# A change to a kernel

A Trainium2 kernel in raw Bass. Each change is traced through the code before it is run; then its result is given, and at the end why.

## The inputs

From the reference program:

~~~python
kernel_name = 'mk_early_fusion_d2_tok_img768_r4_f1f5f2'
~~~

The reference program's inputs, by name, type and shape:

~~~text
x: float32 [16, 3, 96, 96]
txt: float32 [16, 512, 192]
L0_tok_ln_w: float32 [3, 96, 96]
L0_tok_ln_b: float32 [3, 96, 96]
L0_tok_conv_w: float32 [3, 3, 1, 1]
L0_tok_conv_b: float32 [3]
L0_tok_proj_w: float32 [192, 768]
L0_tok_proj_b: float32 [192]
L0_tok_pos_emb: float32 [1, 36, 192]
L0_attn_W_qkv: float32 [192, 576]
L0_attn_W_proj: float32 [192, 192]
L0_attn_b_proj: float32 [192]
L0_attn_proj_mat: float32 [44, 16]
L0_ffn_Wqk: float32 [192, 384]
L0_ffn_bqk: float32 [384]
L0_ffn_Wv: float32 [3, 192, 64]
L0_ffn_bv: float32 [3, 64]
L0_ffn_conv_w: float32 [64, 1, 3]
L0_ffn_conv_b: float32 [64]
L0_ffn_glob: float32 [4, 64]
L0_ffn_pos_bias: float32 [64, 64]
L0_ffn_Wg1: float32 [192, 32]
L0_ffn_bg1: float32 [32]
L0_ffn_Wg2: float32 [32, 3]
L0_ffn_bg2: float32 [3]
L0_ffn_Wp: float32 [192, 192]
L0_ffn_bp: float32 [192]
L1_attn_wq: float32 [192, 192]
L1_attn_bq: float32 [192]
L1_attn_wk: float32 [192, 192]
L1_attn_bk: float32 [192]
L1_attn_wv: float32 [192, 192]
L1_attn_bv: float32 [192]
L1_attn_wo: float32 [192, 192]
L1_attn_bo: float32 [192]
L1_attn_th1_w: float32 [12, 12]
L1_attn_th1_b: float32 [12]
L1_attn_th2_w: float32 [12, 12]
L1_attn_th2_b: float32 [12]
L1_ffn_Ws: float32 [192, 9]
L1_ffn_bs: float32 [9]
L1_ffn_W1: float32 [9, 192, 768]
L1_ffn_b1: float32 [9, 768]
L1_ffn_W2: float32 [9, 768, 192]
L1_ffn_b2: float32 [9, 192]
~~~

## The kernel

This version passes the check below. Parts that the changes do not touch are left out, as marked.

~~~python
from contextlib import ExitStack
import concourse.bass as bass
from concourse import mybir
from concourse.alu_op_type import AluOpType as ALU
ACT = mybir.ActivationFunctionType
AX = mybir.AxisListType
F32, I32, U32 = mybir.dt.float32, mybir.dt.int32, mybir.dt.uint32
B = 16
IMG, PATCH, CH = 96, 16, 3
SIDE = IMG // PATCH
NPATCH = SIDE * SIDE
PIX = CH * PATCH * PATCH
NTXT = 512
N = NPATCH + NTXT
R = 110
T = 5
NP = R * T
LAST = N - R * (T - 1)
D = 192
C = 96
KC = D // C
H = 12
HD = D // H
M = 44
# ... lines 25 to 32 left out
SLOT_TILES = (B * N + E1 * (SL - 1)) // SL
NEG = -1.0e30
QT = 10
QG = 9
NG = 5
GQ = QT * QG
NTILE = NP // QT
QL = NTILE - NG * QG
QH = QT // 2
HQ = H * QH
MR = 64 + HQ + 1
SB = 3
PC = 64
NC = D // PC
HG = H // 4
QB = (4, 6, 0)
KB = 2
# ... lines 50 to 55 stand in the diff
    def __init__(self, nc, name, per, primed=False):
        self.sem, self.per, self.first = nc.alloc_semaphore(name), per, int(primed)
    def prime(self, eng):
        eng.sem_inc(self.sem, self.per)
    def now(self, turn, k):
        return turn * self.per + (self.first * self.per + k)
    def before(self, turn, k):
        assert self.first and k >= 1
        return turn * self.per + k
class Count:
    def __init__(self, nc, name, first=0):
        self.sem, self.first = nc.alloc_semaphore(name), first
    def prime(self, eng):
        eng.sem_inc(self.sem, self.first)
    def at(self, base, k):
# ... lines 71 to 88 left out
def setup(k, A):
# ... lines 90 to 92 left out
    k.ident = nc.alloc_sbuf_tensor("ident", [128, 128], F32)
# ... lines 94 to 96 left out
    k.PS = nc.alloc_psum_tensor("PS", [128, 8, 512], F32)
def early_weights(k, pf_ctx, ga_ctx):
    nc = k.nc
    def sb(ctx, name, shape):
        return ctx.enter_context(nc.sbuf_tensor("w_" + name, shape, F32, side="right"))
# ... lines 102 to 104 left out
    ga.wv = sb(ga_ctx, "ga_wv", [C + 1, KC, D])
    ga.wg1 = sb(ga_ctx, "ga_wg1", [C + 1, KC, HID])
    ga.wg2 = sb(ga_ctx, "ga_wg2", [PC + HID, 2 * E0])
# ... lines 108 to 114 left out
    pf.own34 = sb(pf_ctx, "pf_own34", [2 * M, 2 * (HD + 1)])
    pf.epsrow = sb(pf_ctx, "pf_epsrow", [2 * M + 1, 2 * M])
    pf.eps = sb(pf_ctx, "pf_eps", [128, 1])
def late_weights(k, ctx):
    nc = k.nc
    def sb(name, shape):
        return ctx.enter_context(nc.sbuf_tensor("w_" + name, shape, F32))
    k.th = Core()
    th = k.th
    th.wq = sb("th_wq", [C + 1, KC, NC, PC])
    th.wk = sb("th_wk", [C + 1, KC, D])
    th.wv = sb("th_wv", [C + 1, KC, D])
# ... lines 127 to 129 left out
    th.b1 = sb("th_b1", [MR, 1])
    th.one = sb("th_one", [128, 2])
    th.mix = sb("th_mix", [MR, H, QH])
def text(k, eng, A, images, landed):
# ... lines 134 to 137 left out
    for t in range(1, T):
        n0 = t * R - NPATCH
        eng.dma_start(k.X[0:rows(t), b0 * T + t:b1 * T:T, :], txt[n0:n0 + rows(t)]).then_inc(landed, 16)
def patch_tokens(k, A):
    nc, X, PS = k.nc, k.X, k.PS
    KP = PIX // 128
# ... lines 144 to 146 left out
    with ExitStack() as ctx:
        def sb(name, shape):
            return ctx.enter_context(nc.sbuf_tensor("tk_" + name, shape, F32))
        feat = sb("feat", [C, HM])
        wqk = sb("wqk", [C, KC, 2 * D])
        wT = sb("wT", [C, 2, KC, NC, 2 * PC])
        own = sb("own", [2 * M, 2])
        projT = sb("projT", [128, KP, D])
        weff = sb("weff", [128, KP, D])
        cw = sb("cw", [128, CH * CH])
        cb = sb("cb", [128, CH])
        cbw = sb("cbw", [128, KP, W3])
# ... lines 159 to 165 left out
        xT = sb("xT", [128, 2, KP, W3])
# ... lines 167 to 174 left out
        def sem(name):
            return nc.alloc_semaphore("tk_" + name)
# ... lines 177 to 179 left out
        step, offset, biased, posted = sem("step"), sem("offset"), sem("biased"), sem("posted")
# ... lines 181 to 185 left out
        HC, PAIRS, HV = H // KC, H // 2, HD + 1
        PW = 2 * M + 1
        pieces = A["L0_attn_W_qkv"].rearrange("(c p) n -> p c n", p=PC)
        pf = k.pf
        with nc.Block() as block:
            def take_turned(act, g):
# ... lines 192 to 195 left out
                act.activation(xT[:, g % 2].rearrange("p (a q) n -> p a (q n)", a=2), PS[:, bank:bank + 2, 0:KP // 2 * W3], ACT.Copy) \
# ... lines 197 to 201 left out
            def product(pe, g):
# ... lines 203 to 205 left out
                for q in range(KP):
                    ins = pe.matmul(PS[0:W3, 4 + g % 2, 0:D], xT[:, g % 2, q, :], weff[:, q, :], start=q == 0, stop=q == KP - 1)
                ins.then_inc(prod, 1)
            @block.sync
            def _(sp):
                sp.dma_start(wqk[:], chunked(A["L0_attn_W_qkv"])[:, :, 0:2 * D]).then_inc(wqk_in, 16)
                sp.wait_ge(ez, 1)
                for h in range(HC):
                    sp.dma_start(feat[h * HD:(h + 1) * HD, h * M:(h + 1) * M], A["attn_proj_matT"]).then_inc(feat_in, 16)
# ... lines 215 to 226 left out
                for a in range(2):
                    sp.dma_start(pf.wK[a * PC:(a + 1) * PC, :, HM:HM + D], pieces[:, :, (1 + a) * D:(2 + a) * D]).then_inc(pf_in, 16)
                    sp.dma_start(pf.wQ[a * PC:(a + 1) * PC, :, HM:HM + C], pieces[:, :, a * C:(a + 1) * C]).then_inc(pf_in, 16)
# ... lines 230 to 237 left out
            def _(act):
# ... lines 239 to 249 left out
                for q in range(2):
                    w, sign = ((pf.wQ, 0.5), (pf.wK, -0.5))[q]
                    for a in range(2):
                        act.wait_ge(folded, 2 * q + a + 1)
                        s = slice(a * PC, (a + 1) * PC)
                        act.activation(w[s, :, 0:HM], PS[s, 3 * a:3 * a + 3, 0:HM], ACT.Copy, scale=sign).then_inc(folded_in, 1)
# ... lines 256 to 265 left out
            def _(pool):
# ... lines 267 to 269 left out
                pool.memset(k.ident[:], 0.0).then_inc(filled, 1)
# ... lines 271 to 300 left out
            def _(dve):
# ... lines 302 to 342 left out
                ins.then_inc(offset, 1)
# ... lines 344 to 360 left out
            def _(pe):
# ... lines 362 to 383 left out
                for g in range(NG3):
# ... lines 385 to 394 left out
                    else:
                        pe.wait_ge(offset, 1)
# ... lines 397 to 400 left out
class Norm:
# ... lines 402 to 404 left out
        def sb(n, shape):
            return ctx.enter_context(nc.sbuf_tensor(name + n, shape, F32))
# ... lines 407 to 411 left out
        self.xT = sb("xT", [C + 1, KC, NP])
# ... lines 413 to 439 left out
    def pe(self, pe, b):
        PS, ident = self.k.PS, self.k.ident
        for t in range(T):
            pe.wait_ge(self.xn_ready.sem, self.xn_ready.now(b, t + 1))
            for c in range(KC):
                bank, at = (c, t * R) if t < T - 1 else (2, c * R)
# ... lines 446 to 448 left out
    def act(self, act, b):
        PS, W = self.k.PS, (T - 1) * R
        for c in range(KC):
            act.wait_ge(self.turned.sem, self.turned.now(b, c + 1))
            act.activation(self.xT[0:C, c, 0:W], PS[0:C, c, 0:W], ACT.Copy).then_inc(self.xT_ready.sem, 1)
# ... lines 454 to 456 left out
def kin(c):
    return C + 1 if c == KC - 1 else C
def performer(k, A):
    nc, X, PS, ident = k.nc, k.X, k.PS, k.ident
    EPS, HC, PAIRS = 1e-4, H // KC, H // 2
    HALF = 0.125 ** 0.5
    NT = B * T
# ... lines 464 to 471 left out
    with ExitStack() as ctx:
        def sb(name, shape):
            return ctx.enter_context(nc.sbuf_tensor("pf_" + name, shape, F32))
# ... lines 475 to 479 left out
        xT = sb("xT", [128, 3, NC, NP])
# ... lines 481 to 503 left out
        def sem(name):
            return nc.alloc_semaphore("pf_" + name)
# ... lines 506 to 516 left out
        filled, ready, gm, gsub, gexp = (sem(n) for n in ("filled", "ready", "gm", "gsub", "gexp"))
# ... lines 518 to 532 left out
        with nc.Block() as block:
            @block.sync
            def _(sp):
# ... lines 536 to 551 left out
                for e in range(E0):
                    sp.dma_start(ga.wv[0:C, :, e * HD0:(e + 1) * HD0], chunked(A["L0_ffn_Wv"][e])).then_inc(ga_in, 16)
                    sp.dma_start(ga.wv[C:C + 1, KC - 1, e * HD0:(e + 1) * HD0], row(A["L0_ffn_bv"][e])).then_inc(ga_in, 16)
                sp.dma_start(ga.wg1[0:C], chunked(A["L0_ffn_Wg1"])).then_inc(ga_in, 16)
                sp.dma_start(ga.wg1[C:C + 1, KC - 1, :], row(A["L0_ffn_bg1"])).then_inc(ga_in, 16)
                for i in range(2):
                    e = slice(i * E0, (i + 1) * E0)
                    sp.dma_start(ga.wg2[i * PC:i * PC + HID, e], A["L0_ffn_Wg2"]).then_inc(ga_in, 16)
# ... lines 560 to 565 left out
                for b in range(B):
# ... lines 567 to 569 left out
                    sp.dma_start(spill[b], xT[0:PC, b % 3].rearrange("p c n -> p (c n)")).then_inc(spilled[b % 3], 16)
# ... lines 571 to 779 left out
            def _(act):
                def take(u):
                    if u < NT:
# ... lines 783 to 787 left out
                        act.activation(xT[:, slot(u), :, cols(u)], PS[:, XB + u % 2, 0:NC * R].rearrange("p (c n) -> p c n", c=NC),
                                       ACT.Copy).then_inc(xT_in, 1)
                def keys(u):
# ... lines 791 to 800 left out
                    act.activation(sq[:, u % 4, :], PS[0:R, p, HM:HM + D], ACT.Square, scale=HALF).then_inc(ksq, 1)
# ... lines 802 to 809 left out
                for s in range(KSTEPS):
                    u0, u1 = 2 * s, 2 * s + 1
                    for b in images_at(s, LAG - 2):
                        act.wait_ge(warg, b + 1)
                        act.activation(w[:, b], w[:, b], ACT.Exp, scale=-1.0).then_inc(wexp, 1)
# ... lines 815 to 829 left out
                act.activation(scale[:], scale[:], ACT.Exp).then_inc(gexp, 1)
                def square(u):
# ... lines 832 to 835 left out
                    act.activation(sq[:, u % 4, :].rearrange("p (a n) -> p a n", a=2), PS[0:R, p:p + 2, HM:HM + C], ACT.Square,
                                   scale=HALF).then_inc(qsq, 1)
                def raise_queries(u):
                    act.wait_ge(qsub, u + 1)
                    act.activation(f[:, u % 4, :], f[:, u % 4, :], ACT.Exp).then_inc(qexp, 1)
# ... lines 841 to 970 left out
def gated_attention(k, A):
    nc, X, PS, ident = k.nc, k.X, k.PS, k.ident
    SCALE = HD0 ** -0.5
    HALF = NP // 2
# ... lines 975 to 980 left out
    with ExitStack() as ctx:
        def sb(name, shape):
            return ctx.enter_context(nc.sbuf_tensor("ga_" + name, shape, F32))
        wqk, wv, wg1, wg2, wpa, wpb, cw, cb = (k.ga.wqk, k.ga.wv, k.ga.wg1, k.ga.wg2, k.ga.wpa, k.ga.wpb, k.ga.cw, k.ga.cb)
# ... lines 985 to 988 left out
        blank, drawn, mixed, th_in = (nc.alloc_semaphore("ga_" + n) for n in ("blank", "drawn", "mixed", "th_in"))
# ... lines 990 to 995 left out
        xT = sb("xT", [C + 1, 2, KC, NP])
# ... lines 997 to 1015 left out
        P = sb("P", [R, 4, 2, NP])
# ... lines 1017 to 1019 left out
        def sem(name):
            return nc.alloc_semaphore("ga_" + name)
        ready = sem("ready")
# ... lines 1023 to 1043 left out
        def scores(n, u):
            t = place(n)[1]
            at = 512 * bank_of(n, u)
# ... lines 1047 to 1065 left out
        count = 0
# ... lines 1067 to 1090 left out
        with nc.Block() as block:
            @block.sync
            def _(sp):
                for c in range(NC):
                    sp.dma_start(th.wq[0:C, :, c, :], chunked(A["attn1_wqT"])[:, :, c * PC:(c + 1) * PC]).then_inc(th_in, 16)
                    sp.dma_start(th.wq[C:C + 1, KC - 1, c, :], row(A["L1_attn_bq"])[:, c * PC:(c + 1) * PC]).then_inc(th_in, 16)
# ... lines 1097 to 1107 left out
                for h in range(H):
                    for s in range(2):
                        p = s * 64 + h * QH
                        sp.dma_start(th2[p:p + QH, :], A["attn1_th2_wT"][h:h + 1].broadcast_to([QH, H])).then_inc(th_in, 16)
                        sp.dma_start(th.b1[p:p + QH, :], row(A["L1_attn_th1_b"])[:, h:h + 1].broadcast_to([QH, 1])).then_inc(th_in, 16)
                for h in range(H - 4, H):
                    sp.dma_start(th.wo[h % 4 * 32:h % 4 * 32 + HD, 1, :], A["attn1_woT"][h * HD:(h + 1) * HD, :]).then_inc(th_in, 16)
                sp.dma_start(th.wo[:, 0, :], A["attn1_woT"][0:128, :]).then_inc(th_in, 16)
                for s in range(2):
                    sp.dma_start(th2[s * 64 + HQ:s * 64 + HQ + 1, :], row(A["L1_attn_th2_b"])).then_inc(th_in, 16)
                sp.dma_start(th.wo[HD:HD + 1, 1, :], row(A["L1_attn_bo"])).then_inc(th_in, 16)
                sp.wait_ge(th_in, NTH)
            @block.gpsimd
            def _(pool):
# ... lines 1122 to 1126 left out
                def convolve(p, i, part):
# ... lines 1128 to 1131 left out
                    if part == 0:
# ... lines 1133 to 1139 left out
                        pool.tensor_scalar(side[:, 0], src[:, 0:N], cw[:, 0:1], None, ALU.mult).then_inc(convd, 1)
# ... lines 1141 to 1147 left out
                pool.memset(xT[C:C + 1], 1.0).then_inc(ready, 1)
                pool.wait_ge(ready, 1)
                power(0)
                pool.wait_ge(powed, 1)
                pool.memset(q01[:, :, :, 0:1], 0.0).then_inc(ready, 1)
                pool.wait_ge(ready, 2)
                pool.memset(q01[:, :, :, N + 1:NP + 2], 0.0).then_inc(ready, 1)
                pool.wait_ge(ready, 3)
                pool.memset(qc[:, :, :, N:NP], 0.0).then_inc(ready, 1)
                pool.wait_ge(ready, 4)
                pool.memset(q2[:, :, N:NP], 0.0).then_inc(ready, 1)
                pool.wait_ge(ready, 5)
                pool.wait_ge(xn_in, 2 * T)
                pool.memset(g1[HID:PC], 0.0).then_inc(ready, 1)
                pool.wait_ge(ready, 6)
                pool.memset(g1[HID:HID + 1], 1.0).then_inc(ready, 1)
                pool.wait_ge(ready, 7)
                pool.memset(c2[HD0:HD0 + 1], 1.0).then_inc(ready, 1)
                pool.wait_ge(ready, 8)
# ... lines 1167 to 1172 left out
                pool.affine_select(out=d3[:, 0:H, :], in_=d3[:, 0:H, :], compare_op=ALU.not_equal, fill=1.0, base=0,
                                   pattern=[[-QH, H], [-1, QH]], channel_multiplier=1).then_inc(drawn, 1)
# ... lines 1175 to 1177 left out
                pool.affine_select(out=d3[:, 0:H, :], in_=d3[:, 0:H, :], compare_op=ALU.not_equal, fill=1.0, base=-64,
                                   pattern=[[-QH, H], [-1, QH]], channel_multiplier=1).then_inc(drawn, 1)
                pool.wait_ge(drawn, 5)
                for s in range(2):
                    pool.affine_select(out=d3[:, H, :], in_=d3[:, H, :], compare_op=ALU.not_equal, fill=float(N),
                                       base=-(64 * s + HQ), pattern=[[0, QH]], channel_multiplier=1).then_inc(drawn, 1)
# ... lines 1184 to 1200 left out
            def _(dve):
# ... lines 1202 to 1224 left out
                def take(n, piece):
# ... lines 1226 to 1229 left out
                    if kind == "E":
# ... lines 1231 to 1236 left out
                        dve.tensor_copy(k2[half, p % 2, j * HALF:j * HALF + nn], PS[HD0:128, bank, 0:nn]).then_inc(taken[m % 2], 1)
# ... lines 1238 to 1249 left out
                def gates_first(p):
# ... lines 1251 to 1253 left out
                    def done(ins, at):
                        ins.then_inc(gate, 1)
                        dve.wait_ge(gate, base + at)
# ... lines 1257 to 1265 left out
                def gates_last(p):
# ... lines 1267 to 1269 left out
                    def done(ins, at):
                        ins.then_inc(gate, 1)
                        dve.wait_ge(gate, base + at)
# ... lines 1273 to 1353 left out
            def _(act):
                def take(n, piece):
# ... lines 1356 to 1364 left out
                    if kind == "X":
                        tiles = 2 if j < 2 else 1
                        at = 2 * j * R
# ... lines 1368 to 1388 left out
                for n in range(FIRST, END):
                    s, p = n % STEP, n // STEP
                    ps = pieces(n)
                    if s == 9 and p + 1 < PAIRS:
                        wait_taken(act, (p + 1, ("L", 0, 0)))
                        act.activation(ge[:], gd[:], ACT.Exp).then_inc(gexp, 1)
                    for u in range(2):
                        m = n - TURN
                        if 0 <= m < NS:
# ... lines 1398 to 1402 left out
                            act.activation(PT[:, m % 2, u, 0:tiles, :], PS[0:R, TB, 0:tiles * R].rearrange("p (t n) -> p t n", n=R),
                                           ACT.Copy).then_inc(turned_in, 1)
# ... lines 1405 to 1415 left out
                    if s == 10 and p + 1 < PAIRS:
                        act.wait_ge(gate, 15 * (p + 1) + 8)
                        act.activation(ge[:], gd[:], ACT.Exp).then_inc(gexp, 1)
                    if late(n):
# ... lines 1420 to 1422 left out
                        act.activation(PT[0:LAST, m % 2, :, T - 1, :], PS[0:LAST, MISC[i % 2], 0:2 * R]
                                       .rearrange("p (u n) -> p u n", u=2), ACT.Copy).then_inc(taken[i % 2], 1)
            @block.tensor
            def _(pe):
# ... lines 1427 to 1430 left out
                def give(n, piece):
# ... lines 1432 to 1435 left out
                    at = slice(j * HALF, (j + 1) * HALF)
                    tiles = range(2 * j, min(2 * j + 2, T))
                    def half(wc, rows_out):
                        for c in range(KC):
                            ins = pe.matmul(PS[0:rows_out, bank, 0:HALF], wc(c), xT[0:kin(c), i, c, at], start=c == 0, stop=c == KC - 1)
                        return ins
                    if kind == "X":
                        for t in tiles:
                            q = 2 * T * p + T * i + t
                            pe.wait_ge(xn_in, q + 1)
                            for c in range(KC):
                                x0 = ((t - 2 * j) * KC + c) * R
                                ins = pe.transpose(PS[0:C, bank, x0:x0 + R], xn[:, q % 4, c * C:(c + 1) * C], ident[0:R, 0:R])
                    else:
# ... lines 1450 to 1452 left out
                        pe.wait_ge(ready, 1)
                        if kind == "H":
                            for c in range(KC):
                                for q in range(4):
                                    ins = pe.matmul(PS[q * HID:(q + 1) * HID, bank, 0:HALF], wg1[0:kin(c), c, :],
                                                    xT[0:kin(c), q // 2, c, q % 2 * HALF:(q % 2 + 1) * HALF], start=c == 0, stop=c == KC - 1)
                        elif kind == "Q":
                            ins = half(lambda c: wqk[0:kin(c), c, 0:128], 128)
                        elif kind == "K":
                            ins = half(lambda c: wqk[0:kin(c), c, 128:256], 128)
                        elif kind == "E":
                            ins = half(lambda c: wqk[0:kin(c), c, 256:384], 128)
                        elif kind == "L":
                            pe.wait_ge(ready, 7)
# ... lines 1467 to 1470 left out
                        else:
                            for t in tiles:
                                for c in range(KC):
                                    ins = pe.matmul(PS[0:R, bank, (t - 2 * j) * D:(t - 2 * j + 1) * D], xT[0:kin(c), i, c, t * R:(t + 1) * R],
                                                    wv[0:kin(c), c, :], start=c == 0, stop=c == KC - 1)
                    ins.then_inc(given[m % 2], 1)
                def turn(m, u):
# ... lines 1478 to 1481 left out
                    for kt in range(min(t + 1, 4)):
                        ins = pe.transpose(PS[0:R, TB, kt * R:(kt + 1) * R], P[:, m % 4, u, kt * R:(kt + 1) * R], ident[0:R, 0:R])
                    ins.then_inc(turned, 1)
                def turn_late(m, i):
                    bank = begin(i)
                    for u in range(2):
                        ins = pe.transpose(PS[0:LAST, bank, u * R:(u + 1) * R], P[:, m % 4, u, (T - 1) * R:N], ident[0:R, 0:R])
                    ins.then_inc(given[i % 2], 1)
                def produce(m, i):
# ... lines 1491 to 1493 left out
                    pe.wait_ge(ready, 8)
# ... lines 1495 to 1498 left out
                def score_pair(n):
                    p, t, kind = place(n)
                    s, d, nk = p % 2, t * R, keys(t)
                    if n == 0:
                        pe.wait_ge(ready, 5)
# ... lines 1504 to 1519 left out
                    lo, hi = slice(0, HD0), slice(HD0, 128)
# ... lines 1521 to 1526 left out
                    for a, b in ((0, min(nk, 512)), (512, nk)):
                        if a < b:
                            for u in range(2):
                                at = 512 * bank_of(n, u)
                                ins = pe.matmul(flat[0:R, at + a:at + b], qs[u], ks[u][:, a:b], start=True, stop=True)
# ... lines 1532 to 1551 left out
                def stream(count):
                    for _ in range(count):
                        pe.matmul(PS[:, VB, 0:2 * D], ident[0:C, :], wqk[0:C, 0, :], start=True, stop=True)
                stream(6)
                for n in range(FIRST, END):
                    ps = pieces(n)
                    for u in range(2):
                        if 0 <= n - TURN < NS:
                            turn(n - TURN, u)
                        if n == TURN:
                            stream(1 + u)
                        if FIRST <= n < FIRST + 3 and u == 1:
                            stream(1)
# ... lines 1565 to 1572 left out
                    if spare(n):
                        i = number[n, "spare"]
                        bank = begin(i)
                        pe.matmul(PS[:, bank, 0:D], ident[0:C, :], wqk[0:C, 0, 0:D], start=True, stop=True).then_inc(given[i % 2], 1)
                        pe.matmul(PS[:, bank, D:2 * D], ident[0:C, :], wqk[0:C, 0, D:2 * D], start=True, stop=True).then_inc(taken[i % 2], 1)
                    if 0 <= n + 1 < NS:
                        score_pair(n + 1)
                    if n in (0, 1):
                        stream(1)
                    if 0 <= n - GIVE < NS:
# ... lines 1583 to 1589 stand in the diff
    SLOTS = {3: (("Y03", -1),), 8: (("Y4", -1), ("Xb", 1)), 13: (("Xa", 1),), 17: (("Ra", -1),), 22: (("Rb", -1),),
             26: (("Q0", 1),), 31: (("Q1", 1),), 35: (("Q2", 1),), 40: (("K01", 1), ("La", -1)),
             44: (("K2", 1), ("Lb", -1), ("V4", 1)), 54: (("V03", 1),)}
    wq, wk, wv, wo, ws, th1, b1, one, mix = (k.th.wq, k.th.wk, k.th.wv, k.th.wo, k.th.ws, k.th.th1, k.th.b1, k.th.one, k.th.mix)
    with ExitStack() as ctx:
        def sb(name, shape):
            return ctx.enter_context(nc.sbuf_tensor("th_" + name, shape, F32))
        st = sb("st", [R, 2, T, 6])
        mv = sb("mv", [R, 2, T, 2])
# ... lines 1599 to 1620 stand in the diff
        largest, bias, recip, scaled = sem("largest"), sem("bias"), sem("recip"), sem("scaled")
        qg_in, score, prob, mixed, p2_in, pv, summed = (sem(n) for n in
                                                        ("qg_in", "score", "prob", "mixed", "p2_in", "pv", "summed"))
        spread = sem("spread")
        done = {x: sem(x + "_done") for x in "YXRQKVL"}
        taken = {x: sem(x + "_taken") for x in "YXRQKVL"}
        saved, kept, expert_in, cleared, fetched = (sem(n) for n in ("saved", "kept", "expert_in", "cleared", "fetched"))
        saved_last = sem("saved_last")
        SAVE = 16 * 2 * T
# ... lines 1630 to 1632 left out
        def count(part, im):
# ... lines 1634 to 1638 left out
        for b, i, n in STEPS:
            if 0 <= n + SB < NT:
                tile_at[n + SB] = len(uses)
                uses.append([("T", n + SB)])
# ... lines 1643 to 1650 left out
        def wait_bank(eng, u):
            for part, m in uses[u - SB] if u >= SB else ():
# ... lines 1653 to 1656 left out
                else:
                    eng.wait_ge(taken[part[0]], count(part, m))
                    if part[0] == "Q":
                        eng.wait_ge(spread, count(part, m))
        def save(eng, im, a, landed):
            rows_of = tokens[im * N:(im + 1) * N].rearrange("n (c a d) -> n c a d", c=NC, a=2)
# ... lines 1663 to 1665 left out
        with nc.Block() as block:
            @block.sync
            def _(sp):
                for a in range(2):
                    sp.dma_start(wz[a * PC:(a + 1) * PC], A["L1_ffn_W1"][0].rearrange("(c p) n -> p c n", c=NC)).then_inc(expert_in, 16)
                for f in range(FC):
                    sp.dma_start(bz[:, f:f + 1], A["L1_ffn_b1"][0, f * 128:(f + 1) * 128].rearrange("(p a) -> p a", a=1)).then_inc(expert_in, 16)
                sp.wait_ge(ready, 5)
                for n0, n in ((0, R), (R, SL - R)):
                    sp.dma_start(tokens[B * N + n0:B * N + n0 + n], v[0:n, 1].rearrange("p t h d -> p (t h d)")[:, 0:2 * D]).then_inc(cleared, 16)
                for im in range(B):
# ... lines 1677 to 1679 left out
                    sp.wait_ge(taken["R"], count("Rb", im))
                    if im == 2:
                        sp.wait_ge(kept, 16 * 2)
                        for a in range(2):
                            for b in range(2):
                                xt = turned[b].rearrange("(c p) n -> p c n", p=PC)
                                sp.dma_start(xz[a * PC:(a + 1) * PC, b], xt[:, :, a * HALF:(a + 1) * HALF]).then_inc(fetched, 16)
                    sp.dma_start(turned[im].rearrange("(c p) n -> p c n", c=KC), rT[0:C]).then_inc(kept, 16)
                sp.wait_ge(saved, SAVE * B - 16 * T)
                sp.wait_ge(expert_in, 16 * (2 + FC))
                sp.wait_ge(fetched, 16 * 4)
# ... lines 1691 to 1697 stand in the diff
                pool.wait_ge(powed, 1)
                for i, (a, x) in enumerate(((rT[C:C + 1], 1.0), (qg[:], 0.0), (P[:], 0.0), (v[:], 0.0))):
                    pool.memset(a, x).then_inc(ready, 1)
                    pool.wait_ge(ready, i + 2)
                for b, i, n in STEPS:
                    m = n + SB + 1
                    if is_tile(m):
                        im, at = m // NTILE, m % NTILE * QT
                        if at == 0:
                            pool.wait_ge(taken["Q"], count("Q2", im))
                            pool.wait_ge(spread, count("Q2", im))
                        if m >= SB:
                            pool.wait_ge(score, m - SB + 1)
                        for s in range(2):
                            ins = pool.tensor_tensor(qg[:, m % SB, :, 64 * s:64 * s + HQ].rearrange("p c (h n) -> p c h n", n=QH),
                                                     qT[:, im % 2, :, at + s * QH:at + (s + 1) * QH].unsqueeze(2)
                                                     .broadcast_to([128, NC, H, QH]),
                                                     th1[:].unsqueeze(3).broadcast_to([128, NC, H, QH]), ALU.mult)
# ... lines 1716 to 1726 left out
            def _(dve):
# ... lines 1728 to 1744 left out
                def next_norm(im, i):
                    if i <= T:
                        stat_of(im, 0, i)
                    if i == 6:
                        dve.wait_ge(powed, im + 1)
                        if im:
                            dve.wait_ge(done["X"], count("Xa", im - 1))
                        if im >= 3:
                            dve.wait_ge(done["R"], count("Rb", im - 3))
# ... lines 1754 to 1758 left out
                def last_norm(im, i):
                    if 9 <= i <= 9 + T:
                        if i == 9:
                            dve.wait_ge(taken["Y"], count("Y4", im))
                        stat_of(im, 1, i - 9)
                    if i == 15:
                        dve.wait_ge(rpowed, im + 1)
                        if im + 2 < B:
                            dve.wait_ge(done["X"], count("Xa", im + 2))
                        else:
                            dve.wait_ge(done["R"], count("Rb", im - 1))
# ... lines 1770 to 1777 left out
                def take(part, im, u):
                    bank = 2 * (u % SB)
                    dve.wait_ge(done[part[0]], count(part, im))
# ... lines 1781 to 1786 left out
                    elif part[0] == "Q":
                        if im >= 2:
                            dve.wait_ge(qg_in, (im - 1) * NTILE)
                        for s in range(2):
                            ins = dve.tensor_copy(qT[s * PC:(s + 1) * PC, im % 2, int(part[1]), 0:HALF], PS[0:PC, bank, 0:HALF])
                    elif part[0] == "K":
                        if im >= 2:
                            dve.wait_ge(score, (im - 1) * NTILE)
                        if im >= 2:
                            dve.wait_ge(done["L"], count("La" if part == "K01" else "Lb", im - 2))
                        if part == "K01":
                            ins = dve.tensor_copy(kT[:, im % 2, 0:2], PS[:, bank:bank + 2, 0:HK])
                        else:
                            ins = dve.tensor_copy(kT[:, im % 2, 2], PS[:, bank, 0:HK])
                    else:
                        t0, t1 = (0, 3) if part == "La" else (3, T)
# ... lines 1803 to 1808 stand in the diff
                        m = n + 2
                        p, bank = m % SB, 2 * (tile_at[m] % SB)
                        dve.wait_ge(score, m + 1)
                        dve.tensor_reduce(nmx[:, p:p + 1], PS[0:MR, bank:bank + 2, 0:HK], AX.XY, ALU.max, negate=True) \
                           .then_inc(largest, 1)
                        dve.wait_ge(largest, m + 1)
                        dve.tensor_scalar(nb[:, p:p + 1], nmx[:, p:p + 1], b1[:, 0:1], b1[:, 0:1], ALU.subtract, ALU.add) \
                           .then_inc(bias, 1)
                    if before:
# ... lines 1818 to 1820 left out
                    if is_tile(n + 1):
                        m = n + 1
                        p = m % SB
# ... lines 1824 to 1826 left out
                        if m >= SB:
                            dve.wait_ge(mixed, m - SB + 1)
                        dve.tensor_scalar(mixn[:, p], mix[:], rs[:, p:p + 1], None, ALU.mult).then_inc(scaled, 1)
                    if before and is_tile(n - 1) and before[1] in ENDS:
                        bb, g = before[0], ENDS.index(before[1])
                        nq = GQ if g < NG else QL * QT
                        dve.wait_ge(pv, bb * GROUPS + g + 1)
                        if bb:
                            dve.wait_ge(done["Y"], count("Y4", bb - 1))
                        bank = 2 * (values_at[before] % SB)
                        dve.tensor_tensor(oT[:, :, g * GQ:g * GQ + nq], PS[:, bank, 0:2 * nq].rearrange("p (g n) -> p g n", g=2),
                                          one[:].unsqueeze(2).broadcast_to([128, 2, nq]), ALU.add).then_inc(summed, 1)
# ... lines 1839 to 1844 left out
            def _(act):
                def spread_queries(part, im, u):
                    act.wait_ge(done["Q"], count(part, im))
                    if im >= 2:
                        act.wait_ge(qg_in, (im - 1) * NTILE)
                    for s in range(2):
                        ins = act.activation(qT[s * PC:(s + 1) * PC, im % 2, int(part[1]), HALF:NP],
                                             PS[PC:2 * PC, 2 * (u % SB) + 1, 0:HALF], ACT.Copy)
                    ins.then_inc(spread, 1)
                def take(part, im, u):
                    bank = 2 * (u % SB)
                    act.wait_ge(done[part[0]], count(part, im))
                    if part[0] == "V":
                        if im == 0:
                            act.wait_ge(ready, 5)
                        if im == 1:
                            act.wait_ge(cleared, 32)
                        if im >= 2:
# ... lines 1863 to 1871 stand in the diff
                        to = xT if part[0] == "X" else rT
                        if part == "Xb" and im:
                            act.wait_ge(done["V"], count("V03", im - 1))
                        if part == "Ra" and im:
                            act.wait_ge(done["L"], count("Lb", im - 1))
                            act.wait_ge(kept, 16 * im)
                        if part[1] == "a":
                            ins = act.activation(to[0:C, :, 0:W], PS[0:C, bank:bank + 2, 0:W], ACT.Copy)
                        else:
                            ins = act.activation(to[0:C, :, W:NP], PS[0:C, bank + 1, 0:KC * R].rearrange("p (c n) -> p c n", c=KC),
                                                 ACT.Copy)
                    ins.then_inc(taken[part[0]], 1)
                for b, i, n in STEPS:
                    if is_tile(n):
                        g = min(n % NTILE // QG, NG)
                        at = n % NTILE - g * QG
                        act.wait_ge(mixed, n + 1)
# ... lines 1889 to 1895 stand in the diff
                    for m in filter(is_tile, ahead):
                        p, bank = m % SB, 2 * (tile_at[m] % SB)
# ... lines 1898 to 1904 stand in the diff
                            take(part, im, item_at[b, i])
                        if part[0] == "Q":
                            spread_queries(part, im, item_at[b, i])
            @block.tensor
            def _(pe):
                def turn(bank, part, im):
                    if part[0] == "X":
                        pe.wait_ge(xn_in, T * im + (1 if part == "Xb" else T))
                    elif part == "Ra":
                        pe.wait_ge(ra_in, im + 1)
                    else:
                        pe.wait_ge(rn_in, im + 1)
                    for t in range(T - 1) if part[1] == "a" else (T - 1,):
                        for c in range(KC):
# ... lines 1919 to 1924 stand in the diff
                        ins = turn(bank, part, im)
                    elif part[0] == "Y":
                        pe.wait_ge(summed, (im + 1) * GROUPS)
                        for t in range(4) if part == "Y03" else (4,):
                            to = PS[0:R, bank + t // 2 % 2, t % 2 * D:(t % 2 + 1) * D]
                            for c in range(2):
                                ins = pe.matmul(to, oT[:, c, t * R:(t + 1) * R], wo[:, c, :], start=c == 0, stop=c == 1)
                    elif part[0] == "Q":
                        c = int(part[1])
                        pe.wait_ge(taken["X"], count("Xa", im))
                        for ci in range(KC):
                            for a in range(2):
                                ins = pe.matmul(PS[a * PC:(a + 1) * PC, bank + a, 0:HALF], wq[0:kin(ci), ci, c],
                                                xT[0:kin(ci), ci, a * HALF:(a + 1) * HALF], start=ci == 0, stop=ci == KC - 1)
                    elif part[0] == "K":
                        for c in ((0, 1) if part == "K01" else (2,)):
                            for ci in range(KC):
                                for a in range(2):
                                    ins = pe.matmul(PS[a * PC:(a + 1) * PC, bank + c % 2, 0:HK], wk[0:kin(ci), ci, c * PC:(c + 1) * PC],
# ... lines 1944 to 1953 stand in the diff
                        for t in range(3) if part == "La" else range(3, T):
                            for c in range(KC):
# ... lines 1956 to 1966 stand in the diff
                        p = n % SB
# ... lines 1968 to 1978 stand in the diff
                        p, bank, im = m % SB, 2 * (tile_at[m] % SB), m // NTILE
                        pe.wait_ge(qg_in, m + 1)
                        if m % NTILE == 0:
                            pe.wait_ge(taken["K"], count("K2", im))
                        wait_bank(pe, tile_at[m])
# ... lines 1984 to 1991 stand in the diff
                        for part, im in items(b, i):
                            if b == B and part in TAIL:
                                pe.wait_ge(p2_in, NT)
                                stream(TAIL[part])
                            product(part, im, item_at[b, i])
                    if is_tile(n) and i in ENDS:
                        g = ENDS.index(i)
                        nq = GQ if g < NG else QL * QT
                        pe.wait_ge(p2_in, n + 1)
                        if g == 0:
                            pe.wait_ge(taken["V"], count("V03", b))
                        wait_bank(pe, values_at[b, i])
                        bank = 2 * (values_at[b, i] % SB)
                        for hg in range(HG):
                            for t in range(T):
                                for j in range(4):
                                    if hg < 2:
                                        h, at, c = 2 * j + hg, (2 * j + hg) * 32 - hg * HD, 0
# ... lines 2010 to 2016 stand in the diff
def experts(k, A, out, late):
    nc, X, PS, ident = k.nc, k.X, k.PS, k.ident
    NT, HT, HALF = B * T, B * T // 2, NP // 2
    JT = -(-B * N // SL)
    tokens = nc.dram_tensor("ex_tokens", (B * N + SL, 2 * D), F32, kind="Internal").ap()
    result = out.rearrange("b n d -> (b n) d")
    turned = nc.dram_tensor("ex_turned", (B, D, NP), F32, kind="Internal").ap()
    with ExitStack() as ctx:
        def sb(name, shape, dt=F32, side="left"):
            return ctx.enter_context(nc.sbuf_tensor("ex_" + name, shape, dt, side=side))
# ... lines 2027 to 2029 left out
        x = sb("x", [128, 2, NC, HALF], side="right")
# ... lines 2031 to 2043 left out
        cx = sb("cx", [SL, AHEAD, NC, 2 * PC])
# ... lines 2045 to 2049 left out
        def sem(name):
            return nc.alloc_semaphore("ex_" + name)
        with ExitStack() as first:
            def tmp(name, shape, dt=F32):
                return first.enter_context(nc.sbuf_tensor("ez_" + name, shape, dt))
            h = tmp("h", [128, FC, NP])
# ... lines 2056 to 2067 left out
            count = tmp("count", [R, E1])
# ... lines 2069 to 2098 left out
            with nc.Block() as block:
                @block.sync
                def _(sp):
                    def fetch(b):
                        xt = turned[b].rearrange("(c p) n -> p c n", p=PC)
                        for a in range(2):
                            sp.dma_start(x[a * PC:(a + 1) * PC, b % 2], xt[:, :, a * HALF:(a + 1) * HALF]).then_inc(x_in[b % 2], 16)
# ... lines 2106 to 2109 left out
                    for b in range(B):
# ... lines 2111 to 2114 left out
                        at = result[b * N:(b + 1) * N]
                        sp.dma_start(at[0:N - LAST].rearrange("(t r) d -> r t d", r=R), X[:, b * T:b * T + T - 1, :]).then_inc(kept, 16)
                        sp.dma_start(at[N - LAST:N], X[0:LAST, b * T + T - 1, :]).then_inc(kept, 16)
# ... lines 2118 to 2132 left out
                def _(act):
                    act.wait_ge(routed, 2)
                    act.activation(e[:], e[:], ACT.Exp).then_inc(exped, 1)
                    for b in range(B):
                        for f in range(FC):
# ... lines 2138 to 2141 left out
                            act.activation(h[:, f, :].rearrange("p (a n) -> p a n", a=2), PS[:, bank:bank + 2, 0:HALF],
# ... lines 2143 to 2148 left out
                        for i in firsts:
                            for a in range(2):
                                act.dma_start(w1[a * PC:(a + 1) * PC, i].rearrange("p c f n -> p c (f n)"),
# ... lines 2152 to 2155 left out
                    for j in range(NS):
# ... lines 2157 to 2159 left out
                        act.activation(cxT[:, j % 2].rearrange("p c n -> p (c n)"), PS[:, j % 2, 0:NC * SL], ACT.Copy).then_inc(xcopied, 1)
# ... lines 2161 to 2164 left out
                def _(pool):
# ... lines 2166 to 2188 left out
                    def pick(j):
                        if j >= AHEAD:
                            pool.wait_ge(xturned, j - AHEAD + 1)
                        pool.indirect_dma_start(cx[:, j % AHEAD].rearrange("p c n -> p (c n)"), None, tokens,
                                                bass.IndirectOffsetOnAxis(ap=token_of[:, j:j + 1], axis=0)).then_inc(gathered[j % AHEAD], 16)
# ... lines 2194 to 2363 left out
                def _(pe):
                    for b in range(B):
# ... lines 2366 to 2411 left out
                        if b == FLIP:
# ... lines 2413 to 2417 left out
                            pe.transpose(PS[:, 4, 256:256 + E1 * FC], b1_rows[:], ident[0:E1 * FC, 0:E1 * FC]).then_inc(flipped, 1)
# ... lines 2419 to 2458 left out
    free = set(nc.free_semaphores)
# ... lines 2460 to 2510 left out
~~~

## The check

Each version is built for the chip and then run in the instruction-level simulator with its race detector on. The run must end, and the outputs must be finite and agree with the reference within bounds. A version can fail by a data race, a semaphore race, a deadlock, NaN or inf, wrong values, a read of memory that it has not written, or a refusal by the build. The simulator fills memory that was never written with NaN and refuses most reads of bytes that still belong to an earlier tile.

## Change 1, to the kernel above

~~~diff
--- before.py
+++ after.py
@@ -50,6 +50,10 @@
 VPB = 5
 MB = 6
 VO = T * HQ
+HK = N // 2
+KP = NP // 2 // T
+PK = 64 + KP
+XW = NP + 8
 def rows(t):
     return LAST if t == T - 1 else R
 class Signal:
@@ -1583,7 +1587,7 @@
                         values(n - GIVE)
 def talking_heads(k, A, logits, tokens, turned, wz, bz, xz):
     nc, X, PS, ident = k.nc, k.X, k.PS, k.ident
-    HALF, HK = NP // 2, N // 2
+    HALF = NP // 2
     NT = B * NTILE
     GROUPS = NG + 1
     ENDS = [(g + 1) * QG - 1 for g in range(NG)] + [NTILE - 1]
@@ -1599,22 +1603,22 @@
         ve = sb("ve", [R, 2, T])
         rstd = sb("rstd", [R, 2, T])
         xn = sb("xn", [R, T, D])
-        xT = sb("xT", [C + 1, KC, NP])
+        xT = sb("xT", [C + 1, KC, XW])
         rT = sb("rT", [C + 1, KC, NP])
         qT = sb("qT", [128, 2, NC, NP])
         kT = sb("kT", [128, 2, NC, HK])
-        v = sb("v", [R, 2, T, H, 32])
+        v = sb("v", [128, 2, T, H, 32])
         qg = sb("qg", [128, SB, NC, 2 * 64])
         nmx = sb("nmx", [MR, SB])
         nb = sb("nb", [MR, SB])
         rs = sb("rs", [MR, SB])
         mixn = sb("mixn", [MR, SB, H, QH])
-        P = sb("P", [MR, SB, NP])
-        P2 = sb("P2", [R, T, H, QL * QT])
+        P = sb("P", [MR, SB, 2, HK + 1])
+        P2 = sb("P2", [PK, T, H, QL * QT])
         oT = sb("oT", [128, 2, NP])
         def sem(name):
             return nc.alloc_semaphore("th_" + name)
-        ready = sem("ready")
+        ready, gapped = sem("ready"), sem("gapped")
         var, powed, xn_in = sem("var"), sem("powed"), sem("xn_in")
         rvar, rpowed, ra_in, rn_in = sem("rvar"), sem("rpowed"), sem("ra_in"), sem("rn_in")
         stat = sem("stat")
@@ -1691,7 +1695,8 @@
                 sp.wait_ge(kept, 16 * B)
             @block.gpsimd
             def _(pool):
-                pool.memset(xT[C:C + 1], 1.0).then_inc(ready, 1)
+                pool.memset(xT[C:C + 1, :, 0:NP], 1.0)
+                pool.memset(xT[:, :, NP:XW], 0.0).then_inc(ready, 1)
                 pool.wait_ge(ready, 1)
                 pool.wait_ge(var, 1)
                 pool.tensor_tensor(rstd[:, 0], ve[:, 0], k.mhalf[0:R, 0:T], ALU.pow).then_inc(powed, 1)
@@ -1803,6 +1808,8 @@
                         ins = dve.tensor_copy(logits[:, im * T + t0:im * T + t1, :],
                                               PS[0:R, bank, HK + t0 * E1:HK + t1 * E1].rearrange("p (t e) -> p t e", e=E1))
                     ins.then_inc(taken[part[0]], 1)
+                for q in (32, 96):
+                    dve.memset(PS[q:q + 32, MB:MB + 2, 0:VO], 0.0).then_inc(gapped, 1)
                 before = None
                 for b, i, n in STEPS:
                     if is_tile(n + 2):
@@ -1863,9 +1870,9 @@
                             act.wait_ge(pv, (im - 1) * GROUPS)
                         if part == "V03":
                             ins = act.activation(v[:, im % 2, 0:4, :, 0:HD].rearrange("p (a t) h d -> p a (t h) d", a=2),
-                                                 PS[0:R, bank:bank + 2, 0:2 * D].rearrange("p a (t d) -> p a t d", d=HD), ACT.Copy)
+                                                 PS[:, bank:bank + 2, 0:2 * D].rearrange("p a (t d) -> p a t d", d=HD), ACT.Copy)
                         else:
-                            ins = act.activation(v[:, im % 2, 4, :, 0:HD], PS[0:R, bank + 1, 0:D].rearrange("p (h d) -> p h d", d=HD),
+                            ins = act.activation(v[:, im % 2, 4, :, 0:HD], PS[:, bank + 1, 0:D].rearrange("p (h d) -> p h d", d=HD),
                                                  ACT.Copy)
                     else:
                         W = (T - 1) * R
@@ -1889,7 +1896,7 @@
                         if at == 0 and n:
                             act.wait_ge(pv, n // NTILE * GROUPS + g)
                         act.activation(P2[:, :, :, at * QT:(at + 1) * QT].rearrange("p t h (s n) -> p s (t h) n", s=2),
-                                       PS[0:R, MB:MB + 2, 0:VO].rearrange("p s (x n) -> p s x n", n=QH), ACT.Copy).then_inc(p2_in, 1)
+                                       PS[0:PK, MB:MB + 2, 0:VO].rearrange("p s (x n) -> p s x n", n=QH), ACT.Copy).then_inc(p2_in, 1)
                     ahead = [n + 3] if i in ENDS and n >= 0 else []
                     if not (n >= 1 and (i - 1) % NTILE in ENDS):
                         ahead = [n + 2] + ahead
@@ -1898,7 +1905,7 @@
                         act.wait_ge(bias, m + 1)
                         if m >= SB:
                             act.wait_ge(mixed, m - SB + 1)
-                        act.activation(P[:, p, 0:N].rearrange("p (a n) -> p a n", a=2), PS[0:MR, bank:bank + 2, 0:HK], ACT.Exp,
+                        act.activation(P[:, p, :, 0:HK], PS[0:MR, bank:bank + 2, 0:HK], ACT.Exp,
                                        bias=nb[:, p:p + 1], accum_out=rs[:, p:p + 1]).then_inc(prob, 1)
                     for part, im in items(b, i):
                         if part[0] in "XRV":
@@ -1919,6 +1926,9 @@
                             o, at = (bank + c, t * R) if t < T - 1 else (bank + 1, c * R)
                             ins = pe.transpose(PS[0:C, o, at:at + R], xn[:, t, c * C:(c + 1) * C], ident[0:R, 0:R])
                     return ins
+                def key_pieces(c, t):
+                    x = xT[0:kin(c), c, :]
+                    return bass.AP(x.tensor, x.offset + t * KP, [list(x.ap[0]), [HK, 2], [1, 64]])
                 def product(part, im, u):
                     bank = 2 * (u % SB)
                     if part[0] in "XR":
@@ -1944,10 +1954,9 @@
                                                     xT[0:kin(ci), ci, a * HK:(a + 1) * HK], start=ci == 0, stop=ci == KC - 1)
                     elif part[0] == "V":
                         for t in range(4) if part == "V03" else (4,):
-                            to = PS[0:R, bank + t // 2 if t < 4 else bank + 1, t % 2 * D:(t % 2 + 1) * D]
+                            to = PS[:, bank + t // 2 if t < 4 else bank + 1, t % 2 * D:(t % 2 + 1) * D]
                             for c in range(KC):
-                                ins = pe.matmul(to, xT[0:kin(c), c, t * R:(t + 1) * R], wv[0:kin(c), c, :],
-                                                start=c == 0, stop=c == KC - 1)
+                                ins = pe.matmul(to, key_pieces(c, t), wv[0:kin(c), c, :], start=c == 0, stop=c == KC - 1)
                     else:
                         pe.wait_ge(taken["R"], count("Rb", im))
                         pe.wait_ge(ready, 2)
@@ -1956,11 +1965,11 @@
                                 ins = pe.matmul(PS[0:R, bank, HK + t * E1:HK + (t + 1) * E1], rT[0:kin(c), c, t * R:(t + 1) * R],
                                                 ws[0:kin(c), c, :], start=c == 0, stop=c == KC - 1)
                     ins.then_inc(done[part[0]], 1)
-                def stream(count):
+                def stream(count, bank=MB):
                     for _ in range(count):
-                        pe.matmul(PS[:, MB, 0:2 * D], ident[0:C, :], wk[0:C].rearrange("p c n -> p (c n)"), start=True, stop=True)
+                        pe.matmul(PS[:, bank, 0:2 * D], ident[0:C, :], wk[0:C].rearrange("p c n -> p (c n)"), start=True, stop=True)
                 TAIL = {"Y03": 4, "Ra": 7, "La": 1}
-                stream(5)
+                stream(5, 2 * SB - 1)
                 pe.wait_ge(ready, 1)
                 for b, i, n in STEPS:
                     if is_tile(n):
@@ -1968,11 +1977,14 @@
                         pe.wait_ge(scaled, n + 1)
                         if n:
                             pe.wait_ge(p2_in, n)
+                        else:
+                            pe.wait_ge(gapped, 2)
                         for t in range(T):
-                            for s in range(2):
-                                a = slice(64 * s, 64 * s + HQ + 1)
-                                ins = pe.matmul(PS[0:R, MB + s, t * HQ:(t + 1) * HQ], P[a, p, t * R:(t + 1) * R], mixn[a, p],
-                                                start=True, stop=True)
+                            for a in range(2):
+                                for s in range(2):
+                                    q = slice(64 * s, 64 * s + HQ + 1)
+                                    ins = pe.matmul(PS[64 * a:64 * a + KP, MB + s, t * HQ:(t + 1) * HQ], P[q, p, a, t * KP:(t + 1) * KP],
+                                                    mixn[q, p], start=True, stop=True)
                         ins.then_inc(mixed, 1)
                     if is_tile(n + SB):
                         m = n + SB
@@ -1984,8 +1996,9 @@
                         for c in range(NC):
                             for a in range(2):
                                 s = slice(a * PC, (a + 1) * PC)
-                                ins = pe.matmul(PS[0:MR, bank + a, 0:HK], qg[s, p, c, 0:MR], kT[s, im % 2, c, :],
-                                                start=c == 0, stop=c == NC - 1)
+                                for o, w in ((0, 64), (64, MR)):
+                                    ins = pe.matmul(PS[o:w, bank + a, 0:HK], qg[s, p, c, o:w], kT[s, im % 2, c, :],
+                                                    start=c == 0, stop=c == NC - 1)
                         ins.then_inc(score, 1)
                     if (b, i) in item_at:
                         wait_bank(pe, item_at[b, i])
@@ -2010,7 +2023,7 @@
                                     else:
                                         h, at, c = 8 + j, (8 + j) * 32, 1
                                     ins = pe.matmul(PS[32 * j:32 * j + 32, bank, c * nq:(c + 1) * nq],
-                                                    v[:, b % 2, t].rearrange("p h d -> p (h d)")[:, at:at + 32], P2[:, t, h, 0:nq],
+                                                    v[0:PK, b % 2, t].rearrange("p h d -> p (h d)")[:, at:at + 32], P2[:, t, h, 0:nq],
                                                     start=t == 0 and hg != 1, stop=t == T - 1 and hg != 0)
                         ins.then_inc(pv, 1)
                 stream(6)
~~~

### Trace

1. The hunks in order:
 - Constants `HK=274`, `KP=55`, `PK=119`, `XW=558`. The local `HK` goes and `HALF=275` stays.
 - SBUF: `xT` rows widen to 558, `v` takes 128 partitions, `P` becomes [125,3,2,275], and `P2` gets 119 partitions. Semaphore `gapped` is new.
 - Pool: one memset of the ones row for columns 0:550, then one of the tail columns 550:558, which carries `ready`.
 - DVE: two memsets over banks 6 and 7, partitions 32:64 and 96:128.
 - ScalarE: the V copies take 128 rows, the P2 copy 119 rows, and Exp writes `P[:, p, :, 0:HK]`.
 - PE: `key_pieces` is the new V stationary. The first `stream` moves to bank 5. There is a wait on `gapped`. Mixing is split by key half, scores by output partitions, and values take K=119.

2. Key numbering. N=548, so half a holds keys 274a..274a+273. Chunk t covers 274a + 55t + k, with k in 0..54 on partition 64a+k. Five chunks make 275, one more than HK.
 - For t=4, k=54 the key is 274 (a=0) or 548 (a=1). Would key 274 be counted twice? The P column there is index 274 of a half.
 - Exp writes only 0:274, and the pool writes `(P[:], 0.0)`. That column therefore stays zero in all three slots.
 - The output row is zero in both the head rows and the ones row, so key 274 counts only through a=1, t=0, k=0. Closed.

3. V side. `key_pieces` starts at `x.offset + t*KP` with steps [274,2],[1,64].
 - t=0 reads columns 0..63 and 274..337; t=2 reads 110..173 and 384..447; t=4 reads 220..283 and 494..557.
 - The last column, 557, is inside the 558-wide row of that c. The partition step is taken from `x.ap[0]` and is the tensor's row. Later steps stay within the partition, as the Trainium skill's SBUF page requires of dim 0.
 - Output is 2*64=128 rows, matching `PS[:, ...]`. Row 64a+j of V agrees with row 64a+k of P2.
 - The data is fp32, so fast weight load with its single column step does not apply.

4. Who writes those columns?
 - 0:440 come from `Xa`, 440:550 from `Xb`, 550:558 from the pool memset. The ones row 0:550 comes from the first memset, and row 96 of 550:558 is zero through `xT[:, :, NP:XW]`.
 - The first memset has no increment; does `ready>=1` cover it? Each Q7 core does its share of instruction N before N+1, and completion of N+1 needs all eight cores, so the second one's completion implies the first. The two write disjoint bytes. PE waits `ready, 1` before its steps.
 - Columns 548 and 549 come from transposes of whole `xn` tiles. The old V4 also read them, so a NaN there would already have failed.

5. V03 formerly read only columns 0..439. Now t=3 reads up to 274+165+63=502, which are `Xb` columns. Is `Xb` ordered ahead?
 - SLOTS put `Xb` at 8 and `Xa` at 13. Q waits `taken["X"]` for `count("Xa", im)`, the later part. V4 (44) and V03 (54) follow Q on PE.
 - For the overwrite, ScalarE's next `Xb` waits `done["V"]` for V03 of im-1, the last V part, and the following `Xa` is behind it on ScalarE. Both directions close.

6. Gap rows. The mixing matmul writes partitions 0..54 and 64..118, while the P2 copy reads 0..118 of banks 6 and 7. Who wrote 55..63?
 - DVE's `PS[32:64, MB:MB+2, 0:300]` memset gives zero, fp32, legal in PSUM.
 - Each matmul has `start=True`; the PSUM page says this clears bits, not data, and leaves inactive partitions' data untouched. The zeros survive every tile.
 - PE waits `gapped>=2` at n=0, with both increments from DVE. ScalarE waits `mixed`, behind that PE wait. Thus order runs DVE, PE, ScalarE without a hole or a bank collision.
 - P2 rows 55..63 are zero and V rows 55..63 are finite, so the product adds 0.

7. Does anything spoil the gap? `stream(count, bank=MB)` writes all 128 partitions of bank 6.
 - The first call now names `2*SB-1=5`, so it cannot overlap the DVE memsets. Bank 5 is next used by turn u=2 (banks 4 and 5), written first by PE, in program order.
 - TAIL calls follow `pe.wait_ge(p2_in, NT)`, after the last P2 copy. The final `stream(6)` follows the step loop. Scores, products and values use banks 0..5. Closed.

8. Mixing tiles. Stationary `P[q, p, a, t*55:(t+1)*55]` is 55 columns with K=61; moving `mixn[q, p]` is 60. Output at t=4 is columns 240:300.
 - Row tile s writes only bank 6+s; the half a picks the column tile at partition 0 or 64. The skill forbids different row tiles in one bank together; here each bank has one row tile. Halves a lie in different quadrants.
 - `p2_in>=n` guards the rewrite as before. The slot of P is reused only after `mixed, m - SB + 1`.

9. Scores. Bank `bank + a` belongs to row tile a. Outputs 0:64 and 64:125 occupy quadrants 0-1 and 2-3. Two open accumulation groups in one bank are a danger: the `start` at c=0 of the second comes while the first is open. The zero region is bank × written quadrants, so the first group's bits are not cleared. c=1 and c=2 accumulate correctly.

10. Copies and values.
 - Exp output [125,2,274] equals its input shape. The P2 view has s=2, 60 (t h) and 5; the PSUM view is 2, 60, 5, so it fits.
 - The V03 copy is 2, 24, 16 on both sides, at 128 rows.
 - v is zeroed over all 128 rows before `ready` 5; im=0 waits for it. im=1 waits `cleared, 32`, since sync reads slot 1.
 - Values contract `v[0:119]` with `P2[:, t, h, 0:nq]`, both 119 rows and fully written; output shape is unchanged.

11. Names and space. `patch_tokens` has its own local `KP`, which shadows the new constant. `xT` grows 64 bytes per partition; P stays 550 elements per slot. v and P2 only gain partitions, which an allocation reserves anyway.

12. No fault was met. The riskiest access is the P2 copy of never-multiplied rows 55..63, closed by the DVE memset with `pe.wait_ge(gapped, 2)`. Next is V03's new read of `Xb` columns, closed by Q's wait on `count("Xa", im)`. What remains is the builder's acceptance of a stationary operand with two free dims, against which nothing speaks. The forecast is a pass.

Verdict before the run: it passes the check (chance of passing: 87 in 100).

### Result

The version was refused by the build.

~~~text
AssertionError: matmul: the stationary operand (lhsT) lowers to [[1116, 96], [274, 2], [1, 64]], which must be a [K, M] pattern with exactly one free dimension (got 3 dims including the partition dim); slice or rearrange lhsT so its free dims merge (the compiler back end: "RHS AP can only have one free dimension")
  line 2473, in phase: run(k, *args)
  line 1915, in talking_heads: @block.tensor
  line 2009, in _: product(part, im, item_at[b, i])
  line 1959, in product: ins = pe.matmul(to, key_pieces(c, t), wv[0:kin(c), c, :], start=c == 0, stop=c == KC - 1)
~~~

## Trying a fix

The message says that `lhsT` of the V `pe.matmul` lowers to `[[1116, 96], [274, 2], [1, 64]]`, while one free dimension is allowed. `key_pieces` builds exactly that: 1116 is 2 * 558, the row of the widened `xT`; 96 is `kin(0)`; 274 is `HK`. The runs start 274 apart and are 64 long, so they cannot merge. The change set this off by replacing the slice `xT[0:kin(c), c, t * R:(t + 1) * R]` with `key_pieces(c, t)`. A repair can supply both 64-column runs, each as its own stationary slice, with run a landing on partitions 64a to 64a+63. Splitting the matmul over a does this without moving any data. The other printed stationaries, such as `P[q, p, a, ...]`, `qg[s, p, c, o:w]` and the 32-column slice of `v`, have one free dimension.

~~~diff
--- before.py
+++ after.py
@@ -1927,7 +1927,4 @@
                             ins = pe.transpose(PS[0:C, o, at:at + R], xn[:, t, c * C:(c + 1) * C], ident[0:R, 0:R])
                     return ins
-                def key_pieces(c, t):
-                    x = xT[0:kin(c), c, :]
-                    return bass.AP(x.tensor, x.offset + t * KP, [list(x.ap[0]), [HK, 2], [1, 64]])
                 def product(part, im, u):
                     bank = 2 * (u % SB)
@@ -1955,7 +1952,10 @@
                     elif part[0] == "V":
                         for t in range(4) if part == "V03" else (4,):
-                            to = PS[:, bank + t // 2 if t < 4 else bank + 1, t % 2 * D:(t % 2 + 1) * D]
-                            for c in range(KC):
-                                ins = pe.matmul(to, key_pieces(c, t), wv[0:kin(c), c, :], start=c == 0, stop=c == KC - 1)
+                            for a in range(2):
+                                at = a * HK + t * KP
+                                to = PS[64 * a:64 * a + 64, bank + t // 2 if t < 4 else bank + 1, t % 2 * D:(t % 2 + 1) * D]
+                                for c in range(KC):
+                                    ins = pe.matmul(to, xT[0:kin(c), c, at:at + 64], wv[0:kin(c), c, :],
+                                                    start=c == 0, stop=c == KC - 1)
                     else:
                         pe.wait_ge(taken["R"], count("Rb", im))
~~~

Each stationary is now one run of 64 columns, the last one 494 to 557, inside `XW`. The two halves write quadrants 0-1 and 2-3, and each group ends before the next starts, so no `start` breaks an open sum. All 128 rows are still written, and `done` still rides on the last matmul, so counts stay. The risk is a fault further on that the refusal hid, in the gap memsets or the split mixing and scores; the code shows none. Chance of passing: 87 in 100.

The patched version failed with a data race.

~~~text
RaceCondition: Serialization hazard (Pool instruction with Q7 core 0 writing SBUF partitions 96-111 then Pool instruction with Q7 core 6 writing SBUF partitions 96-111): the earlier instruction is Pool instruction #839 and engine Pool is only synchronized with Pool instructions through #838 when the current instruction issues; two Q7 cores both reading, or both writing, the same 16 SBUF partitions at the same time can corrupt data and hang the Pool engine (seen on trn2 hardware). Make the Pool engine wait for the earlier instruction's completion before it issues the current one.
Earlier instruction:
I-19868 :  PL Memset out=[dt.float32@th_xT_set+107136:[[1116, 1], [558, 2], [1, 550]]] mode=Const constant=1065353216 
Current instruction:
I-19869 :  PL Memset out=[dt.float32@th_xT_set+550:[[1116, 97], [558, 2], [1, 8]]] mode=Const constant=0  update:S[th_ready]++1
~~~

### A second try, on top of the first

The run shows the first fault gone: the build went through, and a second fault that the refusal hid now shows. Pool instruction #839 is the first memset, `xT[C:C + 1, :, 0:NP]`, 550 columns on partition 96. It has no increment. The next memset covers `xT[:, :, NP:XW]`, 97 partitions from 0. Q7 cores count from the operand's start, so core 0 serves partition 96 in the first and core 6 serves it in the second, with no wait between. Disjoint bytes do not help. The change's two memsets set this off. The repair has to keep two cores from both writing partitions 96-111 with no wait between. Giving the whole ones row, tail included, to the first memset and only rows `0:C` to the second does so without a semaphore and leaves the `ready` counts alone.

~~~diff
--- before.py
+++ after.py
@@ -1696,6 +1696,6 @@
             @block.gpsimd
             def _(pool):
-                pool.memset(xT[C:C + 1, :, 0:NP], 1.0)
-                pool.memset(xT[:, :, NP:XW], 0.0).then_inc(ready, 1)
+                pool.memset(xT[C:C + 1], 1.0)
+                pool.memset(xT[0:C, :, NP:XW], 0.0).then_inc(ready, 1)
                 pool.wait_ge(ready, 1)
                 pool.wait_ge(var, 1)
~~~

The first memset uses core 0 on partition 96, the second cores 0 to 5 on partitions 0 to 95, so no group of 16 meets two cores. Core 0 runs them in order, so `ready` still covers both. The ones in columns 550 to 557 only add the bias to V rows 55 to 63, which meet zero rows of `P2`. The risk left is a later fault in the new copies or matmuls that the build alone did not exercise. Chance of passing: 85 in 100.

The patched version passed the check.

The run confirms that both patches together pass; the patched version was not run on a chip. They cure both faults and keep the change, giving up `key_pieces` and the zero tail of row 96. Two forecasts slipped. "the code shows none" is false, since the memset pair was printed. "V rows 55 to 63, which meet zero rows of `P2`" is wrong: columns 550 to 557 give rows 120 to 127, outside `v[0:PK]`.

## Why change 1 failed

The rule for the refusal comes from the message, which quotes the compiler back end: a matmul's stationary operand is a `[K, M]` pattern with one free dimension. Before the change each V stationary was a plain slice of `R` consecutive columns, so the rule was met.

The second fault has its own rule, given by the race message: two Q7 cores must not both read, or both write, the same 16 SBUF partitions at the same time. The Trainium skill's GPSIMD page adds that consecutive Pool instructions are no barrier between cores. Before the change one memset wrote the ones row of `xT`, and `pool.wait_ge(ready, 1)` stood behind it. The change put a second memset ahead of that wait, with another start partition.

On a chip. The build refuses this version, so no program exists and nothing reaches a chip.

The trace in hindsight. Step 3 went wrong. It wrote out the pattern, steps `[274,2]` and `[1,64]`, and tested bounds, the partition step, the output row count and fast weight load, but never whether a stationary operand may have two free dims. Step 12 named exactly that and let it go with "against which nothing speaks", although an absent objection closes nothing. The code gave a sign: the other printed stationary operands, such as `xT[0:kin(c), c, t * R:(t + 1) * R]`, `P[a, p, t * R:(t + 1) * R]` and `qg[s, p, c, 0:MR]`, have one free dim, and this operand alone needed a hand-built `bass.AP`.

Step 4 asked only whether `ready` covers the first memset. Its answer holds: whichever core writes the first one's row finishes it before its part of the second, and the second completes only when all eight cores are done. But it then settled the pair with "The two write disjoint bytes", and never mapped partition 96 to a core in each. The starts are 96 and 0, so core 0 serves partition 96 in the first memset and core 6 in the second, and the run of the first try reported the hazard. The sign was the missing wait: the other printed Pool memsets of this block are each followed by one.

To carry over. When a change gives a matmul without `perf_mode=DoubleRow` a new stationary operand, whether a slice, a rearranged view or a hand-built access pattern, merge its free dims by hand: if more than one remains, the builder refuses it. Give each contiguous or evenly stepped piece its own matmul, or lay the data out so that the free dims merge. When two Pool instructions run with no wait between them, count the Q7 cores from each operand's start partition: disjoint bytes do not excuse two cores that both read, or both write, the same 16 partitions.
